# A change to a kernel

A Trainium2 kernel in raw Bass. Each change is traced through the code before it is run; then its result is given, and at the end why.

## The inputs

From the reference program:

~~~python
kernel_name = 'mk_seq_preln_d2_jaxref_r4_8c3e23'
~~~

The reference program's inputs, by name, type and shape:

~~~text
L0_attn_x: float32 [2, 2048, 256]
L0_attn_Wq: float32 [256, 256]
L0_attn_bq: float32 [256]
L0_attn_Wk: float32 [256, 64]
L0_attn_bk: float32 [64]
L0_attn_Wv: float32 [256, 64]
L0_attn_bv: float32 [64]
L0_attn_Wo: float32 [256, 256]
L0_attn_bo: float32 [256]
L0_attn_g1: float32 [256]
L0_attn_b1: float32 [256]
L0_attn_Wf1: float32 [256, 1024]
L0_attn_bf1: float32 [1024]
L0_attn_Wf2: float32 [1024, 256]
L0_attn_bf2: float32 [256]
L0_attn_g2: float32 [256]
L0_attn_b2: float32 [256]
L0_ffn_wqkv: float32 [2, 256, 1536]
L0_ffn_q_scale: float32 [2, 64]
L0_ffn_k_scale: float32 [2, 64]
L0_ffn_wo: float32 [2, 512, 256]
L0_ffn_ln_g: float32 [2, 256]
L0_ffn_ln_b: float32 [2, 256]
L0_ffn_w1: float32 [2, 256, 1364]
L0_ffn_b1: float32 [2, 1364]
L0_ffn_w2: float32 [2, 682, 256]
L0_ffn_b2: float32 [2, 256]
L1_attn_ln_w: float32 [256]
L1_attn_ln_b: float32 [256]
L1_attn_uv_w: float32 [1152, 256]
L1_attn_uv_b: float32 [1152]
L1_attn_gamma: float32 [2, 128]
L1_attn_beta: float32 [2, 128]
L1_attn_w: float32 [255]
L1_attn_o_w: float32 [256, 512]
L1_attn_o_b: float32 [256]
L1_ffn_weight: float32 [256, 256]
L1_ffn_alpha: float32 [1]
L1_ffn_bias: float32 [256]
~~~

## The kernel

This version passes the check below. Parts that the changes do not touch are left out, as marked.

~~~python
import math
from collections import Counter
from contextlib import ExitStack
import numpy as np
import concourse.bass as bass
from concourse import mybir
F32 = mybir.dt.float32
F32R = mybir.dt.float32r
ALU = mybir.AluOpType
ACT = mybir.ActivationFunctionType
AX = mybir.AxisListType
P = 128
D = 256
KC = D // P
BATCH = 2
SEQ = 2048
NT = SEQ // P
EPS = 1e-5
BANK = 512
A_HEADS, A_KV, A_HD, A_WIN = 16, 4, 16, 64
# ... lines 21 to 23 left out
A_FF = 1024
A_FC = A_FF // P
B_LAYERS, B_HEADS, B_HD, B_WIN = 2, 8, 64, 128
# ... lines 27 to 32 stand in the diff
    return pe.matmul(out, w_hi, x_hi, start=False, stop=last)
def turns(order, steps):
    shifts = [shift for _, _, shift in order]
# ... lines 36 to 48 left out
    def out(self, t, job, cols):
        return self.psum[:, self.banks[self.place[t, job][0]], 0:cols]
# ... lines 51 to 70 left out
    def read(self, t, ins, job):
        ins.then_inc(self.drained[self.place[t, job][0]], 1)
# ... lines 73 to 83 left out
    def out(self, use, cols):
        return self.psum[:, self.place[use][0], 0:cols]
# ... lines 86 to 97 left out
    def read(self, ins, use):
        ins.then_inc(self.drained[self.place[use][0]], 1)
# ... lines 100 to 106 left out
def placed(nc, name, at, shapes):
    tensors = {}
    for n, shape in shapes.items():
# ... lines 110 to 116 stand in the diff
    both = range(BATCH)
    order = {
        "sp": [("vshift", 0, -3), ("load_r", 0, -3), ("values", 0, -3), ("load", 1, -1), ("consts", 0, -1),
# ... lines 120 to 143 left out
    with ExitStack() as ctx:
        def sb(n, shape, dt=F32):
            return ctx.enter_context(nc.sbuf_tensor("a1_" + n, shape, dt))
# ... lines 147 to 150 left out
        gb = sb("gb", [P, 2, KC])
# ... lines 152 to 158 left out
        wo = sb("wo", [P, KC, D])
# ... lines 160 to 164 left out
        w2_hi = sb("w2_hi", [P, fc, D], F32R)
        w2_lo = sb("w2_lo", [P, fc, D], F32R)
        b1_raw = sb("b1_raw", [P, fc])
        b1 = sb("b1", [P, fc])
# ... lines 169 to 205 left out
        mid_hi = sb("mid_hi", [P, fc, BATCH * P], F32R)
        mid_lo = sb("mid_lo", [P, fc, BATCH * P], F32R)
        w1 = nc.alloc_sbuf_tensor_at("a1_w1", [P, KC, A_FF], F32, offset=mid_at)
        w2 = nc.alloc_sbuf_tensor_at("a1_w2", [P, fc, D], F32, offset=mid_at + 4 * KC * A_FF)
# ... lines 210 to 220 left out
        jobs.update(turn_f=["f"], up=["u"], down=["y"], setup_a=["sa"], setup_f=["sf"])
        ring = Ring(sem, psum, "a1_ring", range(8), [(t, (job, b)) for name, t, b in turns(order["pe"], NT)
                                                     if name in jobs and (t == 0 or not name.startswith("setup"))
                                                     for job in jobs[name]])
# ... lines 225 to 243 left out
        def rows_of(a, t, pad=0):
            return a[:, pad + t * P:pad + (t + 1) * P, :].rearrange("b p d -> p b d")
        @block.sync
        def _(sp):
            sp.dma_start(gb[:, 0, :], io["a_g1"]).then_inc(gb_in, 16)
            sp.dma_start(gb[:, 1, :], io["a_b1"]).then_inc(gb_in, 16)
# ... lines 250 to 254 left out
            def consts(t, _):
# ... lines 256 to 264 left out
                sp.wait_ge(consts_ready, 1)
                for k in both:
                    for to in ("Y", "Y1"):
                        sp.dma_start(io[to][k, P - 1:P, :], zero[:]).then_inc(zeroed, 16)
            def load_r(t, _):
# ... lines 270 to 274 left out
                for n, of, at in (("w", "b1_wqkv", 9), ("w1", "b2_w1", 10), ("wo", "b1_wo", 11), ("w2", "b2_w2", 12), ("gb", "b2_gb", 13),
                                  ("b1", "b2_b1", 13)):
                    if t == at:
                        sp.dma_start(raw[n][:], io[of][0]).then_inc(raw_in, 16)
# ... lines 279 to 304 left out
        def _(pool):
            pool.memset(zero[:], 0.0).then_inc(consts_ready, 1)
            pool.memset(power[:], -0.5).then_inc(consts_ready, 1)
            pool.memset(ones[:], 1.0).then_inc(consts_ready, 1)
            pool.memset(e0[:].bitcast(F32), 0.0).then_inc(consts_ready, 1)
            for b in both:
                pool.memset(v_now[b][:], 1.0).then_inc(consts_ready, 1)
                pool.memset(v_back[b][:], 1.0).then_inc(consts_ready, 1)
                pool.memset(kT[b][:].bitcast(F32), 0.0).then_inc(consts_ready, 1)
                pool.memset(qT[b][:].bitcast(F32), 0.0).then_inc(consts_ready, 1)
            pool.wait_ge(consts_ready, n_consts)
            pool.memset(e0[0:1, :].bitcast(F32), 1.0).then_inc(consts_ready, 1)
            pool.memset(e0[32:33, :].bitcast(F32), 1.0).then_inc(consts_ready, 1)
            pool.wait_ge(consts_ready, n_consts + 2)
            def fill(n):
                at = SEQ - P
                rest = at + 2 * C_W
                pool.wait_ge(line_in, 16)
                out, of = ((line[:, 0:at], w_rev[:, 0:1].broadcast_to([P, at])), (line[:, at:at + C_W], w_rev[:]),
                           (line[:, at + C_W:rest], w_rev[:]),
                           (line[:, rest:], w_rev[:, C_W - 1:C_W].broadcast_to([P, C_LINE - rest])))[n]
                pool.tensor_copy(out, of).then_inc(line_filled, 1)
# ... lines 327 to 331 left out
            def with_bias(t, b):
# ... lines 333 to 335 left out
                ring.wait_last_drained(pool, t, ("wo", b))
# ... lines 337 to 353 left out
            def norm_f(t, _):
# ... lines 355 to 359 left out
                for b in both:
                    ring.wait_drained(pool, t, ("wo", b))
# ... lines 362 to 370 left out
        def _(act):
            act.dma_start(wqkv[:], io["a_wqkv"]).then_inc(wqkv_in, 16)
            act.dma_start(bqkv[:], io["a_bqkv"].partition_broadcast(P)).then_inc(wqkv_in, 16)
            act.wait_ge(consts_ready, n_consts + 2)
            act.wait_ge(gb_in, 48)
            for c in range(KC):
                act.activation(shift_rows[:, c, :], ones[:], ACT.Copy, scale=gb[:, 1, c:c + 1]).then_inc(rows_ready, 1)
            act.wait_ge(wqkv_in, 32)
            for c in range(KC):
                act.activation(w_hi[:, c, :], wqkv[:, c, :], ACT.Copy, scale=gb[:, 0, c:c + 1]).then_inc(w_hi_ready, 1)
            def setup_f(t, _):
# ... lines 382 to 384 left out
                for c in range(KC):
                    act.activation(w1_hi[:, c, :], w1[:, c, :], ACT.Copy, scale=gb_f[:, 0, c:c + 1]).then_inc(f_hi_done, 1)
                act.activation(w2_hi[:], w2[:], ACT.Copy).then_inc(f_hi_done, 1)
# ... lines 388 to 399 left out
            def parts_(t, b):
# ... lines 401 to 403 left out
                act.activation(parts[b][:, 0:A_HEADS, 0:4:2, :].bitcast(F32R),
                               rows[:, :, None, :].broadcast_to([P, A_HEADS, 2, A_HD]), ACT.Copy).then_inc(hi_ready[b], 1)
# ... lines 406 to 415 left out
            def exps(t, b, ms):
                for n, m in enumerate(ms):
                    act.wait_ge(top_ready[ms[0]][b], 2 * t + n + 1)
                    for j in range(4):
                        h = 4 * m + j
                        ins = act.activation(probs[b][:, h, :], probs[b][:, h, :], ACT.Exp,
                                             bias=neg_top[b][:, h:h + 1], scale=float(A_HD) ** -0.5)
# ... lines 423 to 442 left out
            def gelu(t, m):
# ... lines 444 to 455 left out
                act.activation(mid_hi[:, 2 * m:2 * m + 2, :], w.rearrange("p (k q) -> p k q", k=2), ACT.Copy)\
                   .then_inc(mid_hi_ready, 1)
# ... lines 458 to 461 left out
        def _(dve):
            own = Links(dve, dve_own)
            dve.wait_ge(consts_ready, n_consts + 2)
            def setup_a(t, _):
# ... lines 466 to 468 left out
                for c in range(KC):
                    dve.wait_ge(w_hi_ready, c + 1)
                    dve.scalar_tensor_tensor(out=w_lo[:, c, :], in0=wqkv[:, c, :], scalar=gb[:, 0, c:c + 1],
                                             in1=w_hi[:, c, :].bitcast(F32), op0=ALU.mult, op1=ALU.subtract).then_inc(w_ready, 1)
# ... lines 473 to 479 left out
                dve.tensor_tensor(b_rows[32:64, :], bqkv[32:64, :], b_rows[32:64, :].bitcast(F32), ALU.subtract).then_inc(b_ready, 1)
                dve.wait_ge(consts_in, 64)
            def setup_f(t, _):
# ... lines 483 to 491 left out
                dve.tensor_tensor(w2_lo[:], w2[:], w2_hi[:].bitcast(F32), ALU.subtract).then_inc(f_split, 1)
# ... lines 493 to 572 left out
            def out(t, b):
                ring.wait_full(dve, t, ("wo", b))
                dve.wait_ge(xb_ready[b], t + 1)
                dve.wait_ge(xn_f_ready, t)
                dve.wait_ge(res_ready, t)
                ring.read(t, dve.tensor_tensor(x1[:, b, :], ring.out(t, ("wo", b), D), xh_bo[b][:], ALU.add), ("wo", b))
            def moments_f(t, _):
                for b in both:
                    ring.wait_drained(dve, t, ("wo", b))
# ... lines 582 to 599 left out
            def gelu(t, m):
                dve.wait_ge(mid_hi_ready, t * pairs + m + 1)
# ... lines 602 to 632 left out
        def _(pe):
            pe.wait_ge(consts_ready, n_consts + 2)
# ... lines 635 to 734 left out
            def out(t, b):
                if ring.apart(t, ("oT", b), ("wo", b)):
                    ring.wait_drained(pe, t, ("oT", b))
                ring.wait_bank(pe, t, ("wo", b))
                for c in range(KC):
                    ins = pe.matmul(ring.out(t, ("wo", b), D), oT[b][:, c, :], wo[:, c, :], start=(c == 0), stop=(c == KC - 1))
                ring.written(t, ins, ("wo", b))
# ... lines 742 to 763 left out
            def down(t, b):
# ... lines 765 to 768 left out
                tok = slice(b * P, (b + 1) * P)
# ... lines 770 to 776 left out
def layer_b(nc, io, psum, sem, raw, early):
    name = "b1"
    both = range(BATCH)
    steps = B_LAYERS * NT
    order = {
# ... lines 782 to 797 left out
        "dve": [("scores", 1, -1), ("scores2", 1, -1), ("turn_r", 0, -1), ("down", 1, -4), ("turn_p", 0, -1),
                ("sums_k", 0, 0), ("spin_k", 0, 0), ("turn_r", 1, -1), ("turn_p", 1, -1), ("swap_f", 0, -2),
                ("swap_f", 4, -3), ("mid", 0, -3), ("swap_f", 1, -2), ("up", 2, -3), ("sums_q", 0, 0), ("spin_q", 0, 0),
                ("sums_k", 1, 0), ("mid", 1, -3), ("moments", 0, -2), ("up", 3, -3), ("spin_k", 1, 0), ("bias", 0, 0),
                ("mid", 2, -3), ("values", 1, -1), ("swap_f", 2, -2), ("norm", 0, -2), ("values", 0, -1), ("up", 4, -3),
                ("swap_f", 5, -3), ("sums_q", 1, 0), ("spin_q", 1, 0), ("turn_qk", 0, 0), ("mid", 3, -3), ("mid", 4, -3),
                ("turn_h", 0, 1), ("up", 5, -3), ("out", 1, -1), ("turn_h", 1, 1), ("turn_f", 0, -2), ("mid", 5, -3),
# ... lines 805 to 811 left out
        "pool": [("project_q", 0, 3), ("swap", 2, 3), ("moments", 0, 1), ("swap", 4, 0), ("turn_o", 1, 2),
                 ("project_k", 1, 3), ("load_r", 0, 0), ("project_q", 1, 3), ("turn_o", 0, 2), ("rope", 0, 4),
                 ("swap", 0, 4), ("swap", 3, 3), ("swap", 1, 4), ("project_k", 0, 4)],
# ... lines 815 to 821 stand in the diff
    slot_of = {head_at(n): n for n in range(B_HEADS)}
    with ExitStack() as ctx:
        def sb(n, shape, dt=F32):
            return ctx.enter_context(nc.sbuf_tensor(f"{name}_sb_{n}", shape, dt))
# ... lines 826 to 829 left out
        def over(n, at, shape):
            return nc.alloc_sbuf_tensor_at(f"{name}_{n}", shape, F32, offset=at)
# ... lines 832 to 834 left out
        wo_hi = sb("wo_hi", [P, pairs, D], F32R)
        wo_lo_at, wo_lo = here(), sb("wo_lo", [P, pairs, D], F32R)
        w1_hi = sb("w1_hi", [P, KC, n_in * P], F32R)
# ... lines 838 to 843 stand in the diff
        w1_next, w2_next = over("w1_next", w1_lo_at, [P, KC, n_in * P]), over("w2_next", w2_lo_at, [P, B_FC, D])
        b2 = sb("b2", [P, D])
        qk_scale = sb("qk_scale", [P, 2, 2, B_HD])
        mask = sb("mask", [P, 2, 2 * P])
        weights_in, raw_hi, raw_split, bias_full, bias_done = (
            sem(f"{name}_{n}") for n in ("weights_in", "raw_hi", "raw_split", "bias_full", "bias_done"))
        w_raw0, wo_raw0, w1_raw0, w2_raw0, gb, b1_raw = (raw[n] for n in ("w", "wo", "w1", "w2", "gb", "b1"))
        power = sb("power", [P, 2 * B_HEADS])
# ... lines 852 to 886 left out
        fT_lo = sb("fT_lo", [P, KC, BATCH * P], F32R)
        gate = [sb(f"gate{k}", [P, BATCH * P]) for k in range(2)]
# ... lines 889 to 895 stand in the diff
                "scores": ["s0", "s1"], "scores2": ["s2", "s3"], "turn_p": ["p0", "p1"], "turn_p2": ["p2", "p3"],
                "turn_r": ["r"], "values": ["o"], "out": ["wo"]}
        jobs.update(turn_f=["f"], up=["w"], down=["y"], bias=["bias"])
        ring = Ring(sem, psum, f"{name}_ring", range(8), [(t, (job, b)) for stage, t, b in turns(order["pe"], steps)
                                                          if stage in jobs and (stage != "bias" or t == 0)
                                                          for job in jobs[stage]])
        consts_ready, rope_loaded, rope_ready = (sem(f"{name}_{n}") for n in ("consts_ready", "rope_loaded", "rope_ready"))
# ... lines 903 to 905 left out
        sq_ready, squares_ready, r_ready, turned = (
            [each(f"{n}_{of}") for of in "qk"] for n in ("sq_ready", "squares_ready", "r_ready", "turned"))
# ... lines 908 to 912 left out
        (var_ready, rstd_ready, xn_ready, f_hi_ready, sum_ready, gate_ready, gate_used, mid_ready, mid_hi_ready,
         mid_lo_ready) = (sem(f"{name}_{n}") for n in (
# ... lines 915 to 917 left out
        next_in, next_f_in = ([sem(f"{name}_{n}{k}") for k in range(m)] for n, m in (("next_in", 5), ("next_f_in", B_FC)))
        early_c = sem(f"{name}_early_c")
        early_in, early_full, early_done, scale_in, b2_in, next_hi, next_lo, next_f_hi, next_f_lo = (sem(f"{name}_{n}") for n in (
            "early_in", "early_full", "early_done", "scale_in", "b2_in", "next_hi", "next_lo", "next_f_hi", "next_f_lo"))
        def tile_rows(a, t, b, cols=slice(0, D), back=0):
            at = (t % NT + 1) * P - back
            return a[b, at:at + P, cols]
        with ExitStack() as prepare:
            setup = prepare.enter_context(nc.Block())
            @setup.gpsimd
            def _(pool):
                pool.memset(power[:], -0.5).then_inc(consts_ready, 1)
                for b in both:
                    pool.memset(v_now[b][:], 1.0).then_inc(consts_ready, 1)
                    pool.memset(v_prev[b][:], 1.0).then_inc(consts_ready, 1)
                    pool.memset(kT_hi[b][:].bitcast(F32), 0.0).then_inc(consts_ready, 1)
                    pool.memset(kT_lo[b][:].bitcast(F32), 0.0).then_inc(consts_ready, 1)
            @setup.sync
            def _(sp):
                for b in both:
                    sp.dma_start(h_in[b][:, 0:P], tile_rows(io["Y"], 0, b, slice(0, P))).then_inc(h_loaded[b], 16)
                    sp.dma_start(h_in[b][:, P:D], tile_rows(io["Y"], 0, b, slice(P, D), 1)).then_inc(h_loaded[b], 16)
                sp.dma_start(rope_in[:], io["b_rope"][:, 0, :, :, :]).then_inc(rope_loaded, 16)
                for dst, src in ((ident[:], io["ident"]), (mask[:], io["b_mask"]),
                                 (qk_scale[:].rearrange("p a q d -> p (a q d)"),
                                  io["b1_scale"][0:1, :].broadcast_to([P, 4 * B_HD])),
                                 (gb_next[:], io["b2_gb"][1]), (b1[:, 1, :], io["b2_b1"][1]),
# ... lines 945 to 948 left out
            def _(act):
                for n in range(3):
                    part = slice(n * B_INNER, (n + 1) * B_INNER)
                    act.activation(w_hi[:, :, part], w_raw0[:, :, part], ACT.Copy).then_inc(raw_hi, 1)
# ... lines 953 to 958 stand in the diff
                for n in range(3):
                    part = slice(n * B_INNER, (n + 1) * B_INNER)
                    dve.wait_ge(raw_hi, n + 1)
                    dve.tensor_tensor(w_lo[:, :, part], w_raw0[:, :, part], w_hi[:, :, part].bitcast(F32), ALU.subtract)\
                       .then_inc(raw_split, 1)
                for c in range(KC):
                    dve.wait_ge(raw_hi, 4 + c)
                    dve.scalar_tensor_tensor(out=w1_lo[:, c, :], in0=w1_raw0[:, c, :], scalar=gb[:, 0, c:c + 1],
                                             in1=w1_hi[:, c, :].bitcast(F32), op0=ALU.mult, op1=ALU.subtract)\
                       .then_inc(raw_split, 1)
                dve.wait_ge(raw_hi, 6)
                dve.tensor_tensor(wo_lo[:], wo_raw0[:], wo_hi[:].bitcast(F32), ALU.subtract).then_inc(raw_split, 1)
                dve.wait_ge(raw_hi, 7)
                dve.tensor_tensor(w2_lo[:], w2_raw0[:], w2_hi[:].bitcast(F32), ALU.subtract).then_inc(raw_split, 1)
                dve.wait_ge(bias_full, 1)
                dve.tensor_tensor(b1[:, 0, :], psum[:, 0, 0:n_in], b1_raw[:], ALU.add).then_inc(bias_done, 1)
                dve.wait_ge(weights_in, 96)
            @setup.tensor
            def _(pe):
                for n in range(n_in):
                    for c in range(KC):
                        ins = pe.matmul(psum[:, 0, n:n + 1], w1_raw0[:, c, n * P:(n + 1) * P], gb[:, 1, c:c + 1],
# ... lines 981 to 983 left out
        def next_part(n):
            if n < 3:
                col = (1, 0, 2)[n]
# ... lines 987 to 992 stand in the diff
                if t == 0:
                    return
# ... lines 995 to 1001 left out
            def residual(t, b):
                ring.wait_last_drained(sp, t, ("wo", b))
# ... lines 1004 to 1006 left out
            def load_f(t, b):
# ... lines 1008 to 1018 left out
                sp.dma_start(x_f[:, b, 0:P], tile_rows(io["Y1"], t, b, slice(0, P))).then_inc(f_loaded[b], 16)
                sp.dma_start(x_f[:, b, P:D], tile_rows(io["Y1"], t, b, slice(P, D), 1)).then_inc(f_loaded[b], 16)
# ... lines 1021 to 1033 left out
            def out(t, b):
                ring.wait_drained(sp, t, ("wo", b))
                sp.dma_start(tile_rows(io["Y1"], t, b), y1[b][:]).then_inc(stored[b], 16)
            def down(t, b):
                ring.wait_drained(sp, t, ("y", b))
                sp.dma_start(tile_rows(io["Y"], t, b), y2[:, b, :]).then_inc(y2_stored[b], 16)
            def swap(t, n):
                if t == NT:
                    raw, job = next_part(n)[0], ("k", "q", "v", "wo", "y")[n]
                    col = (1, 0, 2)[n] if n < 3 else 0
                    for b in both:
                        ring.wait_full(sp, t - 1, (job, b))
                    src = io["b1_wqkv"][1][:, :, col * B_INNER:(col + 1) * B_INNER] if n < 3 else io[("b1_wo", "b2_w2")[n - 3]][1]
# ... lines 1047 to 1053 stand in the diff
                                      "scores2": scores2, "values": values, "out": out, "down": down})
            sp.wait_ge(early_c, 64)
            for b in both:
                sp.wait_ge(k_moved[b], 32 * steps)
                sp.wait_ge(v_kept[b], 16 * steps)
                sp.wait_ge(stored[b], 16 * steps)
                sp.wait_ge(y2_stored[b], 16 * steps)
        @block.gpsimd
        def _(pool):
            pool.wait_ge(consts_ready, 9)
            def rope_(t, _):
                pool.wait_ge(rope_loaded, 16 * t + 16)
                for b in both:
                    for of in turned:
                        pool.wait_ge(of[b], t)
                if t == NT:
# ... lines 1070 to 1074 left out
            def normed(b, n):
                part = slice(n * B_HEADS, n * B_HEADS + B_HEADS)
                return r_norm[b][:, part], squares[b][:, part], power[:, part]
            def project_k(t, b):
# ... lines 1079 to 1087 left out
                pool.tensor_tensor(k, k, r[:, :, None].broadcast_to([P, B_HEADS, B_HD]), ALU.mult).then_inc(k_ready[b], 1)
# ... lines 1089 to 1095 left out
            def turn_o(t, b):
                pool.wait_ge(o_hi_ready[b], t + 1)
                pool.tensor_tensor(oT_lo[b][:], oT[b][:], oT_hi[b][:].bitcast(F32), ALU.subtract).then_inc(o_lo_ready[b], 1)
# ... lines 1099 to 1104 left out
                pool.tensor_tensor(sum_f[:], res_f[:], b2[:, None, :].broadcast_to([P, BATCH, D]), ALU.add)\
                    .then_inc(sum_ready, 1)
            def swap(t, n):
                if t == NT:
                    raw, hi, lo = next_part(n)
                    pool.wait_ge(next_hi, n + 1)
                    pool.tensor_tensor(lo, raw, hi.bitcast(F32), ALU.subtract).then_inc(next_lo, 1)
            in_turns(order["pool"], steps, {"swap": swap, "rope": rope_, "moments": moments, "project_k": project_k, "project_q": project_q,
                                        "turn_o": turn_o, "load_r": load_r})
        @block.scalar
        def _(act):
            act.wait_ge(consts_ready, 9)
            def load(t, b):
                if t == 0:
                    return
                ring.wait_last_full(act, t, ("h", b))
                if t >= NT:
                    act.wait_ge(y2_stored[b], 16 * (t - NT + 1))
                act.dma_start(h_in[b][:, 0:P], tile_rows(io["Y"], t, b, slice(0, P))).then_inc(h_loaded[b], 16)
                act.dma_start(h_in[b][:, P:D], tile_rows(io["Y"], t, b, slice(P, D), 1)).then_inc(h_loaded[b], 16)
            def turn_h(t, b):
                ring.wait_full(act, t, ("h", b))
                ring.wait_last_full(act, t, ("v", b))
                act.activation(hT_hi[b][:], ring.out(t, ("h", b), D).rearrange("p (c q) -> p c q", c=KC), ACT.Copy)\
# ... lines 1129 to 1144 left out
            def turn_qk(t, b):
                ring.wait_full(act, t, ("kT", b))
                act.wait_ge(k_moved[b], 32 * t)
                act.activation(kT_hi[b][:, :, P:2 * P], ring.out(t, ("kT", b), 512).rearrange("p (i q) -> p i q", i=pairs),
                               ACT.Copy).then_inc(k_hi_ready[b], 1)
# ... lines 1150 to 1177 left out
            def turn_r(t, b):
                ring.wait_full(act, t, ("r", b))
                ring.read(t, act.activation(oT[b][:], ring.out(t, ("r", b), 512).rearrange("p (c q) -> p c q", c=pairs), ACT.Copy),
                          ("r", b))
            def turn_o(t, b):
                act.wait_ge(o_ready[b], t + 1)
                ring.wait_last_full(act, t, ("wo", b))
                act.activation(oT_hi[b][:], oT[b][:], ACT.Copy).then_inc(o_hi_ready[b], 1)
            def turn_f(t, _):
                ring.wait_full(act, t, ("f", 0))
                ring.wait_last_full(act, t, ("w", B_FC - 1))
                act.activation(fT_hi[:], ring.out(t, ("f", 0), 512).rearrange("p (c q) -> p c q", c=KC), ACT.Copy)\
                   .then_inc(f_hi_ready, 1)
# ... lines 1191 to 1214 stand in the diff
            in_turns(order["act"], steps, {"swap": swap, "swap_f": swap_f, "load": load, "turn_h": turn_h, "project_k": project_k, "project_q": project_q,
                                       "project_v": project_v, "turn_qk": turn_qk, "scores": scores, "scores2": scores2,
                                       "turn_p2": turn_p2, "spread_r": spread_r, "turn_r": turn_r, "turn_o": turn_o, "turn_f": turn_f, "up": up, "mid": mid_})
        @block.vector
        def _(dve):
            own = Links(dve, dve_own)
            dve.wait_ge(consts_ready, 9)
            def turn_h(t, b):
                dve.wait_ge(h_hi_ready[b], t + 1)
                ring.read(t, dve.tensor_tensor(hT_lo[b][:], ring.out(t, ("h", b), D).rearrange("p (c q) -> p c q", c=KC),
                                             hT_hi[b][:].bitcast(F32), ALU.subtract), ("h", b))
            def sums(t, b, n):
                part = slice(n * B_HEADS, n * B_HEADS + B_HEADS)
                dve.wait_ge(sq_ready[n][b], t + 1)
                own.link(dve.tensor_reduce(squares[b][:, part], qk_sin[b][:, n, :, :], AX.X, ALU.add))
                dve.tensor_scalar(squares[b][:, part], squares[b][:, part], 1e-24, None, ALU.max)\
                   .then_inc(squares_ready[n][b], 1)
            def spin(t, b, n, job):
                dve.wait_ge(rope_ready, t + 1)
                x = ring.out(t, (job, b), B_INNER).rearrange("p (h d) -> p h d", d=B_HD)
                halves = ring.out(t, (job, b), B_INNER).rearrange("p (h a d) -> p h a d", a=2, d=B_HD // 2)
# ... lines 1236 to 1295 left out
            def out(t, b):
                ring.wait_full(dve, t, ("wo", b))
                dve.wait_ge(res_loaded[b], 16 * t + 16)
                dve.wait_ge(stored[b], 16 * t)
                ring.read(t, dve.tensor_tensor(y1[b][:], ring.out(t, ("wo", b), D), res[b][:], ALU.add), ("wo", b))
# ... lines 1301 to 1309 left out
            def norm(t, _):
                dve.wait_ge(rstd_ready, t + 1)
                for b in both:
                    ins = dve.tensor_scalar(xn[:, b, :], x_f[:, b, :], mv[:, b, 0:1], rstd[:, b:b + 1],
                                            ALU.subtract, ALU.mult)
                ins.then_inc(xn_ready, 1)
            def turn_f(t, _):
                dve.wait_ge(f_hi_ready, t + 1)
                ring.read(t, dve.tensor_tensor(fT_lo[:], ring.out(t, ("f", 0), 512).rearrange("p (c q) -> p c q", c=KC),
                                           fT_hi[:].bitcast(F32), ALU.subtract), ("f", 0))
# ... lines 1320 to 1335 stand in the diff
                dve.wait_ge(y2_stored[b], 16 * t)
                ring.read(t, dve.tensor_tensor(y2[:, b, :], ring.out(t, ("y", b), D), sum_f[:, b, :], ALU.add), ("y", b))
            def bias(t, _):
                if t == 0:
                    ring.wait_full(dve, t, ("bias", 0))
                    ring.read(t, dve.tensor_tensor(b1[:, 1, :], ring.out(t, ("bias", 0), n_in), b1[:, 1, :], ALU.add), ("bias", 0))
                    ring.wait_drained(dve, t, ("bias", 0))
# ... lines 1343 to 1349 stand in the diff
                                                       in1=w1_hi[:, c, cols].bitcast(F32), op0=ALU.mult, op1=ALU.subtract)
                    ins.then_inc(next_f_lo, 1)
            in_turns(order["dve"], steps, {"bias": bias, "swap_f": swap_f, "turn_h": turn_h, "sums_k": sums_k, "spin_k": spin_k, "sums_q": sums_q, "spin_q": spin_q,
                                       "turn_qk": turn_qk, "scores": scores, "scores2": scores2, "turn_p": turn_p,
                                       "turn_r": turn_r, "values": values, "out": out,
                                       "moments": moments, "norm": norm, "turn_f": turn_f, "up": up, "mid": mid_,
                                       "down": down})
        @block.tensor
        def _(pe):
            pe.wait_ge(consts_ready, 9)
            def bias(t, _):
                if t == 0:
                    pe.wait_ge(early_in, 16)
                    ring.wait_bank(pe, t, ("bias", 0))
                    for n in range(n_in):
                        for c in range(KC):
                            ins = pe.matmul(ring.out(t, ("bias", 0), n_in)[:, n:n + 1], w1_early[:, c, n * P:(n + 1) * P],
                                            gb_next[:, 1, c:c + 1], start=(c == 0), stop=(c == KC - 1))
                    ring.written(t, ins, ("bias", 0))
# ... lines 1369 to 1374 left out
            def project(t, b, job, n):
                if t == NT:
                    pe.wait_ge(next_lo, (2, 1, 3)[n])
                ring.wait_bank(pe, t, (job, b))
                part = slice(n * B_INNER, (n + 1) * B_INNER)
# ... lines 1380 to 1453 left out
            def out(t, b):
                pe.wait_ge(o_lo_ready[b], t + 1)
                if t == NT:
                    pe.wait_ge(next_lo, 4)
                ring.wait_bank(pe, t, ("wo", b))
                for c in range(pairs):
                    ins = product3(pe, ring.out(t, ("wo", b), D), oT_hi[b][:, c, :], oT_lo[b][:, c, :], wo_hi[:, c, :],
                                   wo_lo[:, c, :], c == 0, c == pairs - 1)
                ring.written(t, ins, ("wo", b))
# ... lines 1463 to 1470 left out
            def up(t, m):
                ring.wait_drained(pe, t, ("f", 0))
# ... lines 1473 to 1479 stand in the diff
                                       fT_hi[:, c, :], fT_lo[:, c, :], c == 0, c == KC - 1)
                ring.written(t, ins, ("w", m))
            def down(t, b):
                if t == NT:
                    pe.wait_ge(next_lo, 5)
                ring.wait_bank(pe, t, ("y", b))
                tok = slice(b * P, (b + 1) * P)
# ... lines 1487 to 1494 stand in the diff
                                      "turn_p": turn_p, "turn_p2": turn_p2, "turn_r": turn_r, "values": values, "out": out,
                                      "turn_f": turn_f, "up": up, "down": down})
C_E, C_S = 512, 128
C_EC = C_E // P
C_W = 2 * P - 1
# ... lines 1500 to 1505 left out
C_EARLY = {"ident": (P,), "w_raw": (KC, C_PROJ), "b_v_raw": (C_E,), "d_w": (KC, D), "rows": (2 * D,), "x_in": (2, D), "y_in": (2, D), "gb": (2, KC)}
C_LINE = 2 * SEQ
C_SPAN = (SEQ - P) + (SEQ - C_CHUNK) + C_CHUNK
def layer_c(nc, io, psum, sem, early):
# ... lines 1510 to 1521 left out
    def pe_order():
        for slot in range(first_slot, last_slot):
            for n in range(2):
# ... lines 1525 to 1534 left out
                if NT <= i < C_TILES and i % NT in project_after:
                    stage, part = project_after[i % NT]
# ... lines 1537 to 1547 left out
        for stage, part in project_after.values():
# ... lines 1549 to 1551 left out
        for stage, at in pe_order():
# ... lines 1553 to 1563 left out
    with ExitStack() as ctx:
        def sb(n, shape, dt=F32):
            return ctx.enter_context(nc.sbuf_tensor(f"c1_{n}", shape, dt))
        def over(n, at, shape, dt=F32):
# ... lines 1568 to 1579 left out
        bias = sb("bias", [P, C_LINE])
        o_b, wo = sb("o_b", [P, D]), sb("wo", [P, C_EC, D])
# ... lines 1582 to 1584 left out
        x_in, y_in, gb, w_raw = (early[n] for n in ("x_in", "y_in", "gb", "w_raw"))
# ... lines 1586 to 1607 left out
        ring = Slots(sem, psum, "c_ring", list(bank_uses()))
# ... lines 1609 to 1621 left out
        def step_rows(a, n, pad=0):
# ... lines 1623 to 1633 left out
        def _(sp):
            def load(n):
# ... lines 1636 to 1645 left out
                if n == 2:
                    toeplitz = bass.AP(tensor=io["LINE"].tensor, offset=P - 1, ap=[[C_LINE - 1, P], [1, C_SPAN]])
                    sp.dma_start(bias[:, 0:C_SPAN], toeplitz).then_inc(bias_in, 16)
# ... lines 1649 to 1701 left out
        def _(pool):
            pool.memset(power[:], -0.5).then_inc(consts_ready, 1)
            pool.memset(ones[:], 1.0).then_inc(consts_ready, 1)
            pool.memset(e0[:].bitcast(F32), 0.0).then_inc(consts_ready, 1)
            pool.wait_ge(consts_ready, 3)
            pool.memset(e0[0:1, :].bitcast(F32), 1.0).then_inc(consts_ready, 1)
            pool.memset(e0[32:33, :].bitcast(F32), 1.0).then_inc(consts_ready, 1)
            pool.wait_ge(consts_ready, 5)
# ... lines 1710 to 1763 left out
        def _(act):
# ... lines 1765 to 1767 left out
            act.wait_ge(consts_ready, 5)
            for c in range(KC):
                act.activation(shift_rows[:, c, :], ones[:], ACT.Copy, scale=gb[:, 1, c:c + 1]).then_inc(rows_ready, 1)
            for c in range(KC):
                act.activation(w_hi[:, c, :], w_raw[:, c, :], ACT.Copy, scale=gb[:, 0, c:c + 1]).then_inc(w_hi_ready, 1)
# ... lines 1773 to 1778 left out
            def base_(n):
# ... lines 1780 to 1783 left out
                for k in range(2):
                    ins = act.activation(base[:, k, :], ring.out(("base", n), 512)[:, k * C_STEP:(k + 1) * C_STEP], ACT.Silu,
                                         bias=b_col[:, C_EC + k:C_EC + k + 1])
# ... lines 1787 to 1811 left out
            def qk(n):
                act.wait_ge(turned_ready, n + 1)
                act.activation(qk_hi[:, :, step_cols(n)], turned[:, :, 0, :], ACT.Copy).then_inc(q_hi_ready, 1)
            def high_part(i):
                act.wait_ge(kern_ready, i + 1)
                act.activation(kern_hi[i % RING][:], kern[i % RING][:], ACT.Copy).then_inc(hi_ready, 1)
            def turn_y(g, c):
                ring.wait_full(act, ("turn_y", (g, c)))
                ring.wait_full(act, ("project", (g, 1)))
                act.activation(yT_hi[:, c, :], ring.out(("turn_y", (g, c)), C_CHUNK), ACT.Copy).then_inc(y_hi_ready, 1)
# ... lines 1822 to 1843 left out
        def _(dve):
            own = Links(dve, dve_own)
            dve.wait_ge(consts_ready, 5)
# ... lines 1847 to 1867 left out
            def weights():
                for c in range(KC):
                    dve.wait_ge(w_hi_ready, c + 1)
                    dve.scalar_tensor_tensor(out=w_lo[:, c, :], in0=w_raw[:, c, :], scalar=gb[:, 0, c:c + 1],
                                             in1=w_hi[:, c, :].bitcast(F32), op0=ALU.mult, op1=ALU.subtract).then_inc(w_ready, 1)
# ... lines 1873 to 1882 left out
                dve.tensor_tensor(b_rows[32:64, :], b_v_raw[32:64, :], b_rows[32:64, :].bitcast(F32), ALU.subtract).then_inc(b_ready, 1)
# ... lines 1884 to 1910 left out
            def qk(n):
                dve.wait_ge(q_hi_ready, n + 1)
                dve.tensor_tensor(qk_lo[:, :, step_cols(n)], turned[:, :, 0, :], qk_hi[:, :, step_cols(n)].bitcast(F32),
                                  ALU.subtract).then_inc(q_lo_ready, 1)
# ... lines 1915 to 1927 left out
            def gate(g):
# ... lines 1929 to 1959 left out
            def out(g, n):
                ring.wait_full(dve, ("ternary", (g, n)))
                ring.read(dve.scalar_tensor_tensor(
                    out=x_out[:, 2 * n:2 * n + 2, :], in0=ring.out(("ternary", (g, n)), 2 * D).rearrange("p (w d) -> p w d", w=2),
                    scalar=alpha[:, 0:1], in1=x_out[:, 2 * n:2 * n + 2, :], op0=ALU.mult, op1=ALU.add), ("ternary", (g, n)))
# ... lines 1965 to 1999 left out
        def _(pe):
            pe.wait_ge(consts_ready, 5)
# ... lines 2002 to 2045 left out
            def v(at):
# ... lines 2047 to 2050 left out
                tok = slice(w * P, (w + 1) * P)
# ... lines 2052 to 2069 left out
            def values(i):
# ... lines 2071 to 2074 left out
                for e in range(C_EC):
                    if j == 0:
                        ring.wait_bank(pe, ("o", (g, e)))
                    cols = slice(e * P, (e + 1) * P)
# ... lines 2079 to 2087 left out
            def project(at):
                g, n = at
                ring.wait_bank(pe, ("project", at))
                for w in range(2):
                    for e in range(C_EC):
                        if n == 0 and w == 0:
                            ring.wait_drained(pe, ("o", (g, e)))
                        tok = (2 * n + w) * P
# ... lines 2096 to 2105 left out
            def ternary(at):
# ... lines 2107 to 2111 left out
                for k in range(2):
                    tok = slice((2 * n + k) * P, (2 * n + k + 1) * P)
# ... lines 2114 to 2140 left out
    two = lambda a, b: np.concatenate([a, b], 1)
# ... lines 2142 to 2156 left out
def build(nc, arrays):
    io = {name: nc.dram_tensor(name, a.shape, F32, kind="ExternalInput").ap() for name, a in arrays.items()}
    for name, shape in SCRATCH.items():
        io[name] = nc.dram_tensor(name, shape, F32, kind="Internal").ap()
    io["out"] = nc.dram_tensor("out", (BATCH, SEQ, D), F32, kind="ExternalOutput").ap()
    with ExitStack() as ctx:
# ... lines 2163 to 2167 left out
        raw = placed(nc, "b1_raw", raw_at(nc), B_RAW)
        phase(layer_a, raw)
        phase(layer_b, raw, early)
        phase(layer_c, early)
def rows(w):
    n, m = w.shape[-2:]
    return np.ascontiguousarray(np.swapaxes(w.reshape(w.shape[:-2] + (n // P, P, m)), -3, -2))
def cols(v):
    return np.ascontiguousarray(np.swapaxes(v.reshape(v.shape[:-1] + (-1, P)), -2, -1))
def swapped(a):
    half = a.shape[-1] // 2
    return np.concatenate([a[..., half:], a[..., :half]], -1)
def paired(a):
# ... lines 2181 to 2189 stand in the diff
    uv_w, uv_b = c["uv_w"].T, c["uv_b"]
    w2_pad = np.zeros((B_LAYERS, B_FC * P - B_HID, D), np.float32)
    arrays = {
        "x0": a["x"],
        "a_wqkv": rows(np.concatenate([paired(a["Wq"]), paired(a["Wk"]), a["Wv"]], 1)),
        "a_bqkv": np.concatenate([paired(a["bq"]), paired(a["bk"]), a["bv"]]),
        "a_wo": rows(a["Wo"]), "a_bo": a["bo"], "a_g1": cols(a["g1"]), "a_b1": cols(a["b1"]),
        "a2_w1": rows(a["Wf1"]), "a2_w2": rows(a["Wf2"]), "a2_b1": cols(a["bf1"]), "a2_b2": a["bf2"].reshape(1, D),
        "a2_gb": np.stack([cols(a["g2"]), cols(a["b2"])], 1),
        "b1_wqkv": rows(f["wqkv"]), "b1_wo": rows(f["wo"]),
        "b1_scale": np.concatenate([f["q_scale"], f["k_scale"], swapped(f["q_scale"]), swapped(f["k_scale"])], -1),
        "b2_w1": rows(gates_and_values(f["w1"])), "b2_b1": cols(gates_and_values(f["b1"])),
        "b2_w2": rows(np.concatenate([f["w2"], w2_pad], 1)), "b2_b2": f["b2"],
# ... lines 2203 to 2222 left out
~~~

## The check

Each version is built for the chip and then run in the instruction-level simulator with its race detector on. The run must end, and the outputs must be finite and agree with the reference within bounds. A version can fail by a data race, a semaphore race, a deadlock, NaN or inf, wrong values, a read of memory that it has not written, or a refusal by the build. The simulator fills memory that was never written with NaN and refuses most reads of bytes that still belong to an earlier tile.

## Change 1, to the kernel above

~~~diff
--- before.py
+++ after.py
@@ -27,6 +27,9 @@
 B_INNER = B_HEADS * B_HD
 B_HID = D * 4 * 2 // 3
 B_FC = -(-B_HID // P)
+B_IN = 2 * B_FC - 1
+B_REST = B_HID - (B_FC - 1) * P
+LOW, HIGH = slice(0, P // 2), slice(P // 2, P)
 def product3(pe, out, w_hi, w_lo, x_hi, x_lo, first, last):
     pe.matmul(out, w_hi, x_lo, start=first, stop=False)
     pe.matmul(out, w_lo, x_hi, start=False, stop=False)
@@ -110,7 +113,7 @@
         tensors[n] = nc.alloc_sbuf_tensor_at(f"{name}_{n}", [P, *shape], F32, offset=at)
         at += -(-4 * math.prod(shape) // 32) * 32
     return tensors
-B_RAW = {"w": (KC, 3 * B_INNER), "wo": (B_HEADS // 2, D), "w1": (KC, 2 * B_FC * P), "w2": (B_FC, D), "gb": (2, KC), "b1": (2 * B_FC,)}
+B_RAW = {"w": (KC, 3 * B_INNER), "wo": (B_HEADS // 2, D), "w1": (KC, B_IN * P), "w2": (B_FC, D), "gb": (2, KC), "b1": (B_IN,)}
 def raw_at(nc):
     return (nc.sbuf_usable_end - sum(-(-4 * math.prod(shape) // 32) * 32 for shape in B_RAW.values())) // 32 * 32
 def layer_a(nc, io, psum, sem, raw):
@@ -815,7 +818,7 @@
     }
     n_qkv = 3 * B_INNER
     pairs = B_HEADS // 2
-    n_in = 2 * B_FC
+    n_in, rest = B_IN, B_FC - 1
     def head_at(n):
         m, j = n // 2, n % 2
         return 2 * (2 * (m // 2) + j) + m % 2
@@ -838,6 +841,7 @@
         w1_lo_at, w1_lo = here(), sb("w1_lo", [P, KC, n_in * P], F32R)
         w2_hi = sb("w2_hi", [P, B_FC, D], F32R)
         w2_lo_at, w2_lo = here(), sb("w2_lo", [P, B_FC, D], F32R)
+        w2_both = sb("w2_both", [P, D], F32R)
         b1 = sb("b1", [P, B_LAYERS, n_in])
         gb_next = sb("gb_next", [P, 2, KC])
         w_next, wo_next = over("w_next", w_lo_at, [P, KC, n_qkv]), over("wo_next", wo_lo_at, [P, pairs, D])
@@ -889,7 +893,7 @@
         mid = [sb(f"mid{k}", [P, BATCH * P]) for k in range(2)]
         mid_at = here()
         mid_hi = sb("mid_hi", [P, B_FC, BATCH * P], F32R)
-        mid_lo = sb("mid_lo", [P, B_FC, BATCH * P], F32R)
+        mid_lo = sb("mid_lo", [P, rest, BATCH * P], F32R)
         w1_early = over("w1_early", mid_at, [P, KC, n_in * P])
         y2 = sb("y2", [P, BATCH, D])
         jobs = {"turn_h": ["h"], "project_k": ["k"], "project_q": ["q"], "project_v": ["v"], "turn_qk": ["kT", "qT"],
@@ -953,6 +957,8 @@
                 for c in range(KC):
                     act.activation(w1_hi[:, c, :], w1_raw0[:, c, :], ACT.Copy, scale=gb[:, 0, c:c + 1]).then_inc(raw_hi, 1)
                 act.activation(wo_hi[:], wo_raw0[:], ACT.Copy).then_inc(raw_hi, 1)
+                for to in (LOW, HIGH):
+                    act.activation(w2_both[to, :], w2_raw0[LOW, rest, :], ACT.Copy)
                 act.activation(w2_hi[:], w2_raw0[:], ACT.Copy).then_inc(raw_hi, 1)
             @setup.vector
             def _(dve):
@@ -987,6 +993,8 @@
                 part = slice(col * B_INNER, (col + 1) * B_INNER)
                 return w_next[:, :, part], w_hi[:, :, part], w_lo[:, :, part]
             return ((wo_next[:], wo_hi[:], wo_lo[:]), (w2_next[:], w2_hi[:], w2_lo[:]))[n - 3]
+        def in_cols(m):
+            return slice(2 * m * P, min(2 * m + 2, n_in) * P)
         @block.sync
         def _(sp):
             def rope_(t, _):
@@ -1047,7 +1055,7 @@
                     sp.dma_start(raw, src).then_inc(next_in[n], 16)
             def swap_f(t, m):
                 if t == NT:
-                    cols = slice(2 * m * P, (2 * m + 2) * P)
+                    cols = in_cols(m)
                     ring.wait_full(sp, t - 1, ("w", m))
                     sp.dma_start(w1_next[:, :, cols], io["b2_w1"][1][:, :, cols]).then_inc(next_f_in[m], 16)
             in_turns(order["sp"], steps, {"swap": swap, "swap_f": swap_f, "rope": rope_, "residual": residual, "load_f": load_f, "load_r": load_r,
@@ -1191,24 +1199,29 @@
             def up(t, m):
                 act.wait_ge(gate_used, t * B_FC + max(m - 1, 0))
                 ring.wait_full(act, t, ("w", m))
-                act.activation(gate[m % 2][:], ring.out(t, ("w", m), 512)[:, 0:256], ACT.Gelu, bias=b1[:, t // NT, 2 * m:2 * m + 1])\
-                   .then_inc(gate_ready, 1)
+                to, of = (slice(0, P), slice(0, P)) if m < rest else (HIGH, LOW)
+                act.activation(gate[m % 2][to, :], ring.out(t, ("w", m), 512)[of, 0:256], ACT.Gelu,
+                               bias=b1[of, t // NT, 2 * m:2 * m + 1]).then_inc(gate_ready, 1)
             def mid_(t, m):
                 if m == 0:
                     ring.wait_last_full(act, t, ("y", 1))
                 if t == 0 and m == 0:
                     act.wait_ge(early_done, 1)
                 act.wait_ge(mid_ready, t * B_FC + m + 1)
-                act.activation(mid_hi[:, m, :], mid[m % 2][:], ACT.Copy).then_inc(mid_hi_ready, 1)
+                at = slice(0, P) if m < rest else LOW
+                act.activation(mid_hi[at, m, :], mid[m % 2][at, :], ACT.Copy).then_inc(mid_hi_ready, 1)
             def swap(t, n):
                 if t == NT:
                     raw, hi, lo = next_part(n)
                     act.wait_ge(next_in[n], 16)
+                    if n == 4:
+                        for to in (LOW, HIGH):
+                            act.activation(w2_both[to, :], w2_next[LOW, rest, :], ACT.Copy)
                     act.activation(hi, raw, ACT.Copy).then_inc(next_hi, 1)
             def swap_f(t, m):
                 if t == NT:
                     act.wait_ge(next_f_in[m], 16)
-                    cols = slice(2 * m * P, (2 * m + 2) * P)
+                    cols = in_cols(m)
                     for c in range(KC):
                         ins = act.activation(w1_hi[:, c, cols], w1_next[:, c, cols], ACT.Copy, scale=gb_next[:, 0, c:c + 1])
                     ins.then_inc(next_f_hi, 1)
@@ -1320,16 +1333,20 @@
             def up(t, m):
                 dve.wait_ge(mid_lo_ready, t * B_FC + max(m - 1, 0))
                 dve.wait_ge(gate_ready, t * B_FC + m + 1)
-                ring.read(t, dve.scalar_tensor_tensor(out=mid[m % 2][:], in0=ring.out(t, ("w", m), 512)[:, 256:512],
-                                                  scalar=b1[:, t // NT, 2 * m + 1:2 * m + 2], in1=gate[m % 2][:],
+                to, of, n = (slice(0, P), slice(0, P), 2 * m + 1) if m < rest else (LOW, HIGH, 2 * m)
+                ring.read(t, dve.scalar_tensor_tensor(out=mid[m % 2][to, :], in0=ring.out(t, ("w", m), 512)[of, n % 2 * 256:n % 2 * 256 + 256],
+                                                  scalar=b1[of, t // NT, n:n + 1], in1=gate[m % 2][of, :],
                                                   op0=ALU.add, op1=ALU.mult), ("w", m))
                 ring.wait_drained(dve, t, ("w", m))
                 dve.sem_inc(gate_used, 1)
                 dve.sem_inc(mid_ready, 1)
             def mid_(t, m):
                 dve.wait_ge(mid_hi_ready, t * B_FC + m + 1)
-                dve.tensor_tensor(mid_lo[:, m, :], mid[m % 2][:], mid_hi[:, m, :].bitcast(F32), ALU.subtract)\
-                   .then_inc(mid_lo_ready, 1)
+                if m < rest:
+                    ins = dve.tensor_tensor(mid_lo[:, m, :], mid[m % 2][:], mid_hi[:, m, :].bitcast(F32), ALU.subtract)
+                else:
+                    ins = dve.tensor_tensor(mid_hi[HIGH, m, :], mid[m % 2][LOW, :], mid_hi[LOW, m, :].bitcast(F32), ALU.subtract)
+                ins.then_inc(mid_lo_ready, 1)
             def down(t, b):
                 ring.wait_full(dve, t, ("y", b))
                 dve.wait_ge(sum_ready, t + 1)
@@ -1343,7 +1360,7 @@
                     dve.sem_inc(early_done, 1)
             def swap_f(t, m):
                 if t == NT:
-                    cols = slice(2 * m * P, (2 * m + 2) * P)
+                    cols = in_cols(m)
                     dve.wait_ge(next_f_hi, m + 1)
                     for c in range(KC):
                         ins = dve.scalar_tensor_tensor(out=w1_lo[:, c, cols], in0=w1_next[:, c, cols], scalar=gb_next[:, 0, c:c + 1],
@@ -1473,7 +1490,7 @@
                 if t == NT:
                     pe.wait_ge(next_f_lo, m + 1)
                 ring.wait_bank(pe, t, ("w", m))
-                for n in (2 * m, 2 * m + 1):
+                for n in range(2 * m, min(2 * m + 2, n_in)):
                     out = ring.out(t, ("w", m), 512)[:, n % 2 * 256:n % 2 * 256 + 256]
                     for c in range(KC):
                         ins = product3(pe, out, w1_hi[:, c, n * P:(n + 1) * P], w1_lo[:, c, n * P:(n + 1) * P],
@@ -1487,8 +1504,12 @@
                 for m in range(B_FC):
                     if b == 0:
                         pe.wait_ge(mid_lo_ready, t * B_FC + m + 1)
-                    ins = product3(pe, ring.out(t, ("y", b), D), mid_hi[:, m, tok], mid_lo[:, m, tok], w2_hi[:, m, :],
-                                   w2_lo[:, m, :], m == 0, m == B_FC - 1)
+                    out = ring.out(t, ("y", b), D)
+                    if m < rest:
+                        product3(pe, out, mid_hi[:, m, tok], mid_lo[:, m, tok], w2_hi[:, m, :], w2_lo[:, m, :], m == 0, False)
+                    else:
+                        pe.matmul(out, mid_hi[:, m, tok], w2_lo[:, m, :], start=False, stop=False)
+                        ins = pe.matmul(out, mid_hi[:, m, tok], w2_both[:], start=False, stop=True)
                 ring.written(t, ins, ("y", b))
             in_turns(order["pe"], steps, {"bias": bias, "turn_h": turn_h, "project_k": project_k, "project_q": project_q,
                                       "project_v": project_v, "turn_qk": turn_qk, "scores": scores, "scores2": scores2,
@@ -2181,9 +2202,11 @@
     n = a.shape[-1] // (2 * A_HD)
     return np.swapaxes(a.reshape(a.shape[:-1] + (2, n, A_HD)), -3, -2).reshape(a.shape)
 def gates_and_values(w):
-    pad = np.zeros(w.shape[:-1] + (B_FC * P - B_HID,), w.dtype)
-    a, g = (np.concatenate([part, pad], -1).reshape(w.shape[:-1] + (B_FC, P)) for part in (w[..., :B_HID], w[..., B_HID:]))
-    return np.stack([g, a], -2).reshape(w.shape[:-1] + (2 * B_FC * P,))
+    a, g = w[..., :B_HID], w[..., B_HID:]
+    whole = B_HID - B_REST
+    pairs_ = np.stack([part[..., :whole].reshape(w.shape[:-1] + (B_FC - 1, P)) for part in (g, a)], -2)
+    pad = np.zeros(w.shape[:-1] + (P // 2 - B_REST,), w.dtype)
+    return np.concatenate([pairs_.reshape(w.shape[:-1] + (2 * whole,)), g[..., whole:], pad, a[..., whole:], pad], -1)
 def layout(i):
     a, f, c, d = ({k[len(p):]: v for k, v in i.items() if k.startswith(p)} for p in (
         "L0_attn_", "L0_ffn_", "L1_attn_", "L1_ffn_"))
~~~

### Trace

1. The hunks in order.
   - New constants: B_IN, B_REST, LOW, HIGH.
   - B_RAW `w1` and `b1` shrink to B_IN blocks.
   - `n_in` becomes B_IN and `rest = B_FC - 1`.
   - New SBUF tensor `w2_both` [P, D] F32R.
   - `mid_lo` shrinks to `rest` blocks, with `w1_early` laid over `mid_hi` and `mid_lo`.
   - Setup on ACT fills `w2_both`.
   - `in_cols(m)` is used by SP, ACT and DVE in `swap_f`.
   - ACT `up`, `mid_` and `swap`, and DVE `up` and `mid_`, get half-partition forms for m = rest.
   - PE `up` runs one block for the last m. PE `down` uses two matmuls for the last m.
   - `gates_and_values` gets a new host layout.

2. Constants. B_HID = 2048 // 3 = 682, so B_FC = 6, B_IN = 11, rest = 5 and B_REST = 682 - 640 = 42. P // 2 = 64 and the pad is 22. Host layout: `whole` = 640, and five (g, a) pairs give 1280 columns. Then come g 42, pad 22, a 42, pad 22, which is 128, for a total of 1408 = 11 * 128. For `b1`, shape (2, 1364) reshapes to (2, 5, 128), stacks to (2, 5, 2, 128) and flattens to 1280. `cols` then yields [2, 128, 11]. This matches `b1` [P, 2, 11] and raw `b1` (11).

3. Does `w1_early` still fit over its hosts? It needs 2 * 1408 * 4 = 11264 bytes. `mid_hi` is 6 * 256 * 4 = 6144 and `mid_lo` is 5 * 1024 = 5120, together 11264. The fit is exact, so `y2` behind them is untouched. `mid_` on ACT still waits `early_done` at t = 0, m = 0. Every DVE write into this region, the new HIGH one included, follows `mid_hi_ready`.

4. Space. `w1_hi` and `w1_lo` shrink by 1024 bytes each, `mid_lo` by 1024, and `w2_both` adds 1024. Raw `w1` shrinks by 1024; raw `b1` stays at 64 bytes after rounding (44 against 48). So `raw_at` moves up while the layer's own tensors move down or stay. `w2_both` itself sits where the shrunken stack had room, so no new overlap with raw follows.

5. PE `up`, m = 0: range(0, 2), two halves of the bank. m = 5: range(10, min(12, 11)), so only n = 10, columns 0:256. Partitions 0-63 hold gates and 64-127 hold values. Does a reader touch columns 256:512, which this use never writes? ACT reads `[LOW, 0:256]`. DVE has n = 10, n % 2 = 0, and reads `[HIGH, 0:256]`. Both lie in the written area, and DVE follows ACT through `gate_ready`.

6. Operand legality at m = 5. ACT takes input LOW and bias `b1[LOW, ., 10:11]`, with output `gate[1][HIGH]`. DVE takes in0 from PSUM at partition 64, the scalar at 64 and in1 `gate[1][HIGH]` at 64, with output `mid[1][LOW]`. The Trainium skill's hang condition needs two SBUF tensor inputs in different quadrants. Here only one tensor input is in SBUF, and the pointer scalar shares its quadrant. An output in another quadrant appears in that page only as a cause of holding. In DVE `mid_` both inputs start at 0 and the output at 64, so that condition is unmet as well.

7. Buffer reuse. `gate[1]` at m = 5 was last used at m = 3, and ACT waits `gate_used` >= 6t + 4, which counts m = 0..3. At t + 1, m = 1 the wait is 6(t + 1), which covers m = 5. `mid[1]` is written at m = 5 after `mid_lo_ready` >= 6t + 4, so m = 3 was read by ACT and DVE. Counts per step remain six on each semaphore, since the new DVE branch also reaches `ins.then_inc(mid_lo_ready, 1)`.

8. Can DVE overwrite `mid_hi[HIGH, 5, :]` while PE still reads the previous step's? ACT's `mid_` at m = 0 waits `ring.wait_last_full(act, t, ("y", 1))`. The DVE write waits `mid_hi_ready` >= 6t + 6, which comes from ACT after that wait. PE has finished both `down` passes by then. In the forward direction, PE waits `mid_lo_ready` >= 6t + 6 before reading the combined block, and this covers ACT's LOW half transitively.

9. Arithmetic in `down`, m = 5. The stationary operand holds hi in rows 0-63 and lo in rows 64-127. Against `w2_lo[:, 5, :]`, rows 64-127 are host padding (`w2_pad` covers index 682 up), so their lo part is 0 - 0 = 0 and only hi * w_lo remains. Against `w2_both`, hi * w_hi + lo * w_hi is added. These are the three terms of `product3`. Rows 42-63 carry zero weights and biases, giving gelu(0) * 0 = 0, so no NaN arises. The start flag is set only at m = 0, and stop falls on the final matmul, which also goes to `ring.written`.

10. Who writes `w2_both` first? Setup ACT copies `w2_raw0[LOW, 5, :]` to both halves with no increment. The following ACT copy increments `raw_hi` to 7, and DVE waits for 7 in setup. The skill says ScalarE is strict FIFO; its own timing shows neighbouring ACTIVATEs overlapping, so the question is whether the later increment covers the earlier writes. `swap_f` rests on the same completion order: only its last c increments, while DVE consumes both c. PE reads `w2_both` only in the main block, long after, behind a chain that runs from later ACT instructions through `mid_hi_ready` to DVE's `mid_lo_ready`.

11. Refill at t = NT. SP waits `ring.wait_full(sp, t - 1, (job, b))` for y on both b. The last PE matmul of each is the one that reads `w2_both`. Its DMA raises `next_in[4]`, and ACT waits 16 before rewriting `w2_both`, so there is no write under a read. Does pool overwrite `w2_next` (shared with `w2_lo`) under the new ACT reads? Pool waits `next_hi`, incremented by the later ACT copy. PE waits `next_lo` >= 5, all five parts, before `down` at NT, so it sees the new `w2_both`.

12. `swap_f` with m = 5: slice(1280, 1408), identical on SP, ACT and DVE, inside 1408. The bias matmuls run n = 0..10 into 11 columns, read as `n_in` columns. The lines that load `w1_early` are left out; they are unchanged, and the array and tile shapes shrink together.

13. The change is forecast to hold. The riskiest new access is the uncounted `w2_both` write: its refill is closed by the y `wait_full` plus `next_in[4]`, and its use by `pe.wait_ge(next_lo, 5)`. A smaller residue is the cross-partition output, for which no printed rule gives a refusal.

Verdict before the run: it passes the check (chance of passing: 87 in 100).

### Result

The version passed the check.

## Why change 1 passed

A near version failed with a data race:

~~~text
RaceCondition: Serialization hazard (Pool instruction with Q7 core 4 writing SBUF partitions 64-79 then Pool instruction with Q7 core 0 writing SBUF partitions 64-79): the earlier instruction is Pool instruction #256 and engine Pool is only synchronized with Pool instructions through #247 when the current instruction issues; two Q7 cores both reading, or both writing, the same 16 SBUF partitions at the same time can corrupt data and hang the Pool engine (seen on trn2 hardware). Make the Pool engine wait for the earlier instruction's completion before it issues the current one.
Earlier instruction:
[cut]
~~~

From that version to this one (the hunks that bear on the fault; 7 others are left out):

~~~diff
--- before.py
+++ after.py
@@ -842,4 +842,5 @@
         w2_hi = sb("w2_hi", [P, B_FC, D], F32R)
         w2_lo_at, w2_lo = here(), sb("w2_lo", [P, B_FC, D], F32R)
+        w2_both = sb("w2_both", [P, D], F32R)
         b1 = sb("b1", [P, B_LAYERS, n_in])
         gb_next = sb("gb_next", [P, 2, KC])
@@ -936,5 +937,4 @@
                     pool.memset(kT_hi[b][:].bitcast(F32), 0.0).then_inc(consts_ready, 1)
                     pool.memset(kT_lo[b][:].bitcast(F32), 0.0).then_inc(consts_ready, 1)
-                pool.memset(w2_lo[HIGH, rest, :].bitcast(F32), 0.0).then_inc(consts_ready, 1)
             @setup.sync
             def _(sp):
@@ -958,8 +958,7 @@
                     act.activation(w1_hi[:, c, :], w1_raw0[:, c, :], ACT.Copy, scale=gb[:, 0, c:c + 1]).then_inc(raw_hi, 1)
                 act.activation(wo_hi[:], wo_raw0[:], ACT.Copy).then_inc(raw_hi, 1)
-                act.activation(w2_hi[:, 0:rest, :], w2_raw0[:, 0:rest, :], ACT.Copy)
                 for to in (LOW, HIGH):
-                    ins = act.activation(w2_hi[to, rest, :], w2_raw0[LOW, rest, :], ACT.Copy)
-                ins.then_inc(raw_hi, 1)
+                    act.activation(w2_both[to, :], w2_raw0[LOW, rest, :], ACT.Copy)
+                act.activation(w2_hi[:], w2_raw0[:], ACT.Copy).then_inc(raw_hi, 1)
             @setup.vector
             def _(dve):
@@ -977,7 +976,5 @@
                 dve.tensor_tensor(wo_lo[:], wo_raw0[:], wo_hi[:].bitcast(F32), ALU.subtract).then_inc(raw_split, 1)
                 dve.wait_ge(raw_hi, 7)
-                dve.tensor_tensor(w2_lo[:, 0:rest, :], w2_raw0[:, 0:rest, :], w2_hi[:, 0:rest, :].bitcast(F32), ALU.subtract)
-                dve.tensor_tensor(w2_lo[LOW, rest, :], w2_raw0[LOW, rest, :], w2_hi[LOW, rest, :].bitcast(F32), ALU.subtract)\
-                   .then_inc(raw_split, 1)
+                dve.tensor_tensor(w2_lo[:], w2_raw0[:], w2_hi[:].bitcast(F32), ALU.subtract).then_inc(raw_split, 1)
                 dve.wait_ge(bias_full, 1)
                 dve.tensor_tensor(b1[:, 0, :], psum[:, 0, 0:n_in], b1_raw[:], ALU.add).then_inc(bias_done, 1)
@@ -1517,5 +1510,5 @@
                     else:
                         pe.matmul(out, mid_hi[:, m, tok], w2_lo[:, m, :], start=False, stop=False)
-                        ins = pe.matmul(out, mid_hi[:, m, tok], w2_hi[:, m, :], start=False, stop=True)
+                        ins = pe.matmul(out, mid_hi[:, m, tok], w2_both[:], start=False, stop=True)
                 ring.written(t, ins, ("y", b))
             in_turns(order["pe"], steps, {"bias": bias, "turn_h": turn_h, "project_k": project_k, "project_q": project_q,
~~~

The delicate place is block `rest` of the second weight. Rows 64 to 127 of the stationary operand hold the low part of `mid`, so `w2_lo` must be zero there, while the hi weights must appear in both halves.

This version puts the duplicate in its own tensor, `w2_both`. `w2_hi[:]` therefore stays a true copy of `w2_raw0[:]`, and the full DVE subtract yields 0 - 0 in the padded rows of `w2_lo`. At the refill, Pool's full subtract does the same.

The near version duplicated inside `w2_hi` and so had to zero the rows with `pool.memset(w2_lo[HIGH, rest, :].bitcast(F32), 0.0)`. That operand starts at partition 64, so its Q7 core 0 writes 64-79. The preceding memsets start at 0, so their core 4 writes 64-79. The message's gap from #247 to #256 is nine instructions, which matches the nine memsets before it, so the earlier one is likely `kT_lo[1]`, with no Pool wait between.

The deciding rule is the message's: Pool must wait for the earlier completion before a different core writes the same 16 partitions. Here the HIGH memset is gone, and the nine setup memsets that remain are all full tiles from partition 0.

The trace in hindsight. The forecast was right. Step 9 decided it: the `w2_pad` rows make the lo part 0 - 0, so no separate zeroing is needed, and the two matmuls give the three terms. The trace did not look at the start partitions of Pool operands, which is where the near version broke; the change itself adds no Pool instruction. Step 8's finished `down` passes rest on a PE order left out, though `if b == 0` suggests it. Step 10 took the later ACT increment to cover the uncounted `w2_both` writes, and step 12 left the `w1_early` load unseen. The result settles these doubts for the simulator, as it does the cross-partition outputs of step 6; on the chip they are not run.

To carry over. When a change packs two parts into partition halves, check who supplies the zero rows. If a Pool instruction starting at partition 64 does it, check for a wait after earlier Pool instructions that start at 0 and cover those partitions.
